# A change to a kernel

A Trainium2 kernel in raw Bass. Each change is traced through the code before it is run; then its result is given, and at the end why.

## The inputs

The reference program's inputs, by name, type and shape:

~~~text
x: float32 [8, 112, 256]
ctx_1024: float32 [8, 375, 256]
condB_tau: float32 [8]
fside_BxS2_0: float32 [8, 375]
condB_pt: float32 [8]
_lenS2: int32 [8]
L0_xcond_Wq: float32 [256, 256]
L0_xcond_bq: float32 [256]
L0_xcond_Wk: float32 [256, 256]
L0_xcond_bk: float32 [256]
L0_xcond_Wv: float32 [256, 256]
L0_xcond_bv: float32 [256]
L0_xcond_Wo: float32 [256, 256]
L0_xcond_bo: float32 [256]
L0_ffn_w1: float32 [1024, 256]
L0_ffn_conv_w: float32 [1024, 1, 3]
L0_ffn_conv_b: float32 [1024]
L0_ffn_w2: float32 [256, 1024]
L1_xcond_W_a: float32 [256, 256]
L1_xcond_W_c: float32 [256, 512]
L1_ffn_W1: float32 [8, 256, 1024]
L1_ffn_b1: float32 [8, 1024]
L1_ffn_W2: float32 [8, 1024, 256]
L1_ffn_b2: float32 [8, 256]
L1_ffn_Wr: float32 [256, 8]
L1_ffn_br: float32 [8]
~~~

## The kernel

This version passes the check below. Parts that the changes do not touch are left out, as marked.

~~~python
import concourse.bass as bass
from concourse import mybir
from contextlib import ExitStack, nullcontext
def pixart_block(nc, A, out):
    fp32 = mybir.dt.float32
    bf16 = mybir.dt.bfloat16
    i32 = mybir.dt.int32
    ALU = mybir.AluOpType
    ACT = mybir.ActivationFunctionType
    X = mybir.AxisListType.X
    B, T, D = A["x"].shape
    L = A["ctx_1024"].shape[1]
    NH, DK = 16, 16
    KT = 3
    LT = L // KT
    DC = D // 128
    HM = NH // DC
    HG = 4
    NG = NH // HG
    F0 = A["w1T"].shape[1] // DC
    M0 = F0 // 128
    NE, _, F1 = A["L1_ffn_W1"].shape
    M1 = F1 // 128
    FB = F1 + D
# ... lines 25 to 27 left out
    TERMS = [(0, 0), (0, 1), (0, 2), (1, 0), (1, 1), (2, 0)]
    KS = 16 * len(TERMS)
    KD = KS + 3
    KX = KD + 3
# ... lines 32 to 35 left out
    with ctx:
        def sb(name, shape, dt=fp32):
            return ctx.enter_context(nc.sbuf_tensor(name, shape, dt))
        def sem(name):
            return ctx.enter_context(nc.semaphore(name))
        def dram(name, shape, dt=fp32):
            return nc.dram_tensor(name, shape, dt).ap()
        d_k = [dram(f"d_k{i}", [DC, 3, 128, L], bf16) for i in range(2)]
        d_q = [dram(f"d_q{i}", [DC, 3, 128, T], bf16) for i in range(2)]
        d_nm = [dram(f"d_nm{i}", [3 * NH, T], bf16) for i in range(2)]
        d_delta = dram("d_delta", [B, 3, L], bf16)
        d_mask = dram("d_mask", [B, 3 * L])
        d_x3 = dram("d_x3", [B, T, D])
        d_xn3 = dram("d_xn3", [B, T, D])
        d_eb = dram("d_eb", [3, NE, FB], bf16)
        XW = 2 * D + 2
        d_xs = dram("d_xs", [NB * 128, XW])
        EW = DC * F1 + M1 * D
        W = sb("W", [128, NE, EW])
        late = W[:, :, :].rearrange("p e n -> p (e n)")
        LATE0 = 3 * EW
        taken = [LATE0]
        def carve(words):
            a = taken[0]
# ... lines 60 to 67 stand in the diff
        kr = carve(DC * L).rearrange("p (m l) -> p m l", m=DC)
# ... lines 69 to 74 stand in the diff
        WvT = sb("WvT", [128, DC, D])
        WoT = sb("WoT", [128, DC, D])
        WcT = sb("WcT", [128, 2 * DC, D])
        Wa = sb("Wa", [128, DC, D])
        w1T = sb("w1T", [128, DC, F0], bf16)
        w2T = sb("w2T", [128, M0, D], bf16)
        C_ID, C_BQ, C_BK, C_BV, C_CW, C_CB, C_WR, C_TAU, C_BO, C_BR, C_END = CONST_COLS
        consts = sb("consts", [128, C_END])
        idf = consts[:, C_ID:C_BQ]
        bq = consts[:, C_BQ:C_BK]
        bk = consts[:, C_BK:C_BV]
        bv = consts[:, C_BV:C_CW]
        cw = consts[:, C_CW:C_CB].rearrange("p (m j) -> p m j", j=3)
        cb = consts[:, C_CB:C_WR]
        Wr = consts[:, C_WR:C_TAU].rearrange("p (k e) -> p k e", e=NE)
        tau = consts[:, C_TAU:C_BO]
        bo_b = consts[0:T, C_BO:C_BR]
        br_b = consts[0:T, C_BR:C_END]
        bk4 = sb("bk4", [128, DC])
        idb = sb("idb", [128, 128], bf16)
        onesf = sb("onesf", [128, 128])
        onesb = sb("onesb", [128, 128], bf16)
# ... lines 97 to 105 stand in the diff
        hold = sb("hold", [128, HOLD])
        used = [0]
        def hb(rows, *dims, dt=fp32):
            n = 1
            for d in dims:
                n *= d
            words = n if dt == fp32 else (n + 1) // 2
            a = used[0]
            used[0] += words
            assert used[0] <= HOLD, used[0]
            v = hold[0:rows, a:a + words]
            if dt != fp32:
                v = v.bitcast(dt)
            if len(dims) == 2:
                v = v.rearrange("p (a b) -> p a b", a=dims[0])
            if len(dims) == 3:
                v = v.rearrange("p (a b c) -> p a b c", a=dims[0], b=dims[1])
# ... lines 123 to 127 left out
        qt3 = hb(128, DC, 3, T, dt=bf16)
        x0 = [hb(T, D) for i in range(2)]
        x0b = [hb(T, D) for i in range(2)]
        osb = hb(128, HG * T)
        on = hb(T, D)
        onT = hb(128, DC, T)
        x1 = hb(T, D)
        xn = hb(T, D)
        xq = hb(T, D, dt=bf16)
        xqT = hb(128, DC, T, dt=bf16)
        amc = hb(128, T)
        cxT = [None] * 4
        for n in range(4):
            cxT[(B + n) % 4] = hb(128, DC, L)
        FREE = used[0] - DC * L
        cx_t = hb(LT, KT, D)
        x2 = hb(T, D)
# ... lines 145 to 151 stand in the diff
        xn2T = hb(128, DC, T)
        tT = hb(128, DC, T)
        cT = hb(128, DC, T)
        thx = hb(T, D)
        scr = hb(T, L)
        big = W[:, NE - 1, :]
        hs = big[:, 0:M0 * (T + 2)].rearrange("p (m t) -> p m t", m=M0)
        yc = big[:, 1024:1024 + M0 * T].rearrange("p (m t) -> p m t", m=M0)
        th = big[:, 2048:2048 + M0 * T].rearrange("p (m t) -> p m t", m=M0)
        hq = big[:, 3072:3072 + M0 * T // 2].bitcast(bf16).rearrange("p (m t) -> p m t", m=M0)
        stB = big[:, 1920:1920 + T]
        dg = big[0:T, 2944:2944 + T]
        used[0] = 0
        xall = hb(T, B, XW)
        w8 = hb(T, B, NE)
        thr, cmp1 = (hb(128, NE, NB - NE + 1) for _ in range(2))
        jix = hb(128, NB, NE - 1)
# ... lines 169 to 171 left out
        assert used[0] <= FREE
# ... lines 173 to 177 left out
        oh, m_d3, m_e3, base = (hb(T, B, NE) for _ in range(4))
# ... lines 179 to 181 left out
        nblk, bs = (hb(128, NE) for _ in range(2))
# ... lines 183 to 188 left out
        ebt = w2T[0:3 * NE, :, :].rearrange("p m d -> p (m d)")[:, 0:FB]
        lgall = sb("lgall", [T, B, NE])
        mx = sb("mx", [T, NH])
        rs = sb("rs", [T, NH])
        nr = sb("nr", [T, NH])
        nm = sb("nm", [T, 3, NH], bf16)
        nmT = sb("nmT", [3 * NH, T], bf16)
# ... lines 196 to 220 left out
        wscl_made = sem("wscl_made")
        win_loaded = sem("win_loaded")
        mask_written = sem("mask_written")
# ... lines 224 to 246 left out
        exp_done = sem("exp_done")
        f_ps = sem("f_ps")
        g_made = sem("g_made")
        gauss_made = sem("gauss_made")
        gelu_done = sem("gelu_done")
        h1_ps = sem("h1_ps")
        hT_ps = sem("hT_ps")
        hT_sb = sem("hT_sb")
        h_evac = sem("h_evac")
        h_ps = sem("h_ps")
        hq_ready = sem("hq_ready")
        idents = sem("idents")
        iota_made = sem("iota_made")
        k_evac = sem("k_evac")
        k_ps = sem("k_ps")
        k_written = sem("k_written")
        kh_made = sem("kh_made")
# ... lines 264 to 269 stand in the diff
        m_e = sem("m_e")
        m_iota = sem("m_iota")
        m_oh = sem("m_oh")
        m_slots = sem("m_slots")
        msk_loaded = sem("msk_loaded")
        mx_done = sem("mx_done")
        mx_loaded = sem("mx_loaded")
        nmT_ps = sem("nmT_ps")
        nmT_sb = sem("nmT_sb")
        nm_loaded = sem("nm_loaded")
        nm_ready = sem("nm_ready")
        nm_written = sem("nm_written")
        o_evac = sem("o_evac")
        on_ready = sem("on_ready")
        ones_made = sem("ones_made")
        oT_ps = sem("oT_ps")
        onT_ps = sem("onT_ps")
# ... lines 287 to 309 left out
        filled = sem("filled")
# ... lines 311 to 346 left out
        ln_rstd = [sem(f"ln_rstd{i}") for i in range(4)]
# ... lines 348 to 358 left out
        def _(sp):
            def rows(b):
                if b >= 2:
                    sp.wait_ge(x0b_ready, b - 1)
                if b >= 1:
                    sp.wait_ge(xn0_ready, b)
                sp.dma_start(x0[b % 2][:, :], A["x"][b]).then_inc(x_loaded, 16)
            @batch
            def p_ctx(b):
                if b >= 4:
                    sp.wait_ge(v_ps, b - 3)
                    sp.wait_ge(sc_ps, b - 3)
                sp.dma_start(cxT[b % 4][:, :, :], A["ctxT"][b]).then_inc(cxT_loaded[b % 4], 16)
            @batch
            def p_rows(b):
                if b > 0:
                    rows(b)
            @batch
            def p_stackk(b):
# ... lines 378 to 385 stand in the diff
                for lo, n in ((0, 3), (48, 2), (80, 1)):
                    sp.dma_start(kst[b % 2][lo:lo + 16 * n].rearrange("p (m h) l -> p m (h l)", m=DC), src[0:16 * n]).then_inc(kst_loaded, 16)
                sp.dma_start(kst[b % 2][KS:KD], d_delta[b].unsqueeze(1).to_broadcast([3, NH, L])).then_inc(kst_loaded, 16)
            @batch
            def p_stackq(b):
                sp.wait_ge(qt3_ready, b + 1)
                sp.dma_start(d_q[b % 2].rearrange("m t p l -> p (m t) l"), qt3.rearrange("p m t l -> p (m t) l")).then_inc(q_written, 16)
                sp.wait_ge(q_written, 16 * (b + 1))
                src = d_q[b % 2].rearrange("m t (d h) l -> (t d) m (h l)", h=HM)
                for r, (tq, _) in enumerate(TERMS):
                    sp.dma_start(qst[b % 2][16 * r:16 * r + 16].rearrange("p (m h) l -> p m (h l)", m=DC),
                         src[16 * tq:16 * tq + 16]).then_inc(qst_loaded, 16)
            @batch
            def a_stack(b):
                sp.wait_ge(nmT_sb, b + 1)
                sp.dma_start(d_nm[b % 2], nmT[:, :]).then_inc(nm_written, 16)
                sp.wait_ge(nm_written, 16 * (b + 1))
                sp.dma_start(qst[b % 2][KD:KX].rearrange("p h t -> p (h t)"), d_nm[b % 2].rearrange("(t h) n -> t (h n)", t=3)).then_inc(nm_loaded, 16)
            @batch
            def u_cx(b):
                if b >= 1:
                    sp.wait_ge(c_ps, b)
                sp.dma_start(cx_t[:, :, :], A["ctx_1024"][b].rearrange("(k p) d -> p k d", p=LT)).then_inc(cxt_loaded, 16)
            @batch
            def u_mask(b):
                if b == 0:
                    sp.wait_ge(mask_written, 16)
# ... lines 413 to 416 left out
            def store(b):
                sp.wait_ge(x3_ready, b + 1)
                sp.dma_start(d_x3[b], x3).then_inc(x3_stored, 16)
                sp.wait_ge(xn3_ready, b + 1)
                sp.dma_start(d_xn3[b], xm[:, :]).then_inc(xn3_stored, 16)
            @batch
            def u_store(b):
                if b < B - 1:
                    store(b)
            @batch
            def w_mask(b):
                if b == 0:
                    sp.wait_ge(gauss_made, 1)
                    sp.dma_start(d_mask, prep8[:, 3:6, :].rearrange("b k l -> b (k l)")).then_inc(mask_written, 16)
            @batch
            def w_eb(b):
                if b == 0:
# ... lines 434 to 440 stand in the diff
            rows(0)
            p_ctx(0)
            sp.dma_start(WkT[:, :, :, :], A["WkT"]).then_inc(wk_loaded, 16)
# ... lines 444 to 455 stand in the diff
                if i >= 3:
                    p_ctx(i + 1)
                w_eb(i)
                p_rows(i + 2)
                u_mask(i - 1)
# ... lines 461 to 468 stand in the diff
            sp.dma_start(ebt, d_eb.rearrange("t e f -> (t e) f")).then_inc(ebt_loaded, 16)
            sp.wait_ge(x3_stored, 16 * (B - 1))
            sp.wait_ge(xn3_stored, 16 * (B - 1))
            sp.dma_start(xall[:, 0:B - 1, 0:D], d_xn3[0:B - 1].rearrange("b t d -> t b d")).then_inc(mx_loaded, 16)
            sp.dma_start(xall[:, 0:B - 1, D:2 * D], d_x3[0:B - 1].rearrange("b t d -> t b d")).then_inc(mx_loaded, 16)
            store(B - 1)
            sp.wait_ge(x3_stored, 16 * B)
            sp.dma_start(xall[:, B - 1, D:2 * D], d_x3[B - 1]).then_inc(mx_loaded, 16)
            sp.wait_ge(xn3_stored, 16 * B)
            sp.dma_start(xall[:, B - 1, 0:D], d_xn3[B - 1]).then_inc(mx_loaded, 16)
            sp.wait_ge(scattered, 16 * B)
            sp.wait_ge(sel_ready, 1)
            total = blocks(sp)
            for j in range(NB):
                with filled_block(sp, total, j - 1):
                    if j >= 4:
                        sp.wait_ge(y_sb, j - 3)
                    sp.dma_start(xsb[:, j % 4, :], d_xs[128 * j:128 * j + 128, :]).then_inc(xs_loaded[j % 4], 16)
        @block.tensor
        def _(pe):
            def mm(o, l, r, start, stop):
                return pe.matmul(o, lhsT=l, rhs=r, start=start, stop=stop, skip_group_check=True)
            def tr(o, i, ident):
                n = i.shape[0]
                return pe.transpose(o, i, ident[0:n, 0:n])
            @batch
            def w_sum(b):
                if b == 0:
                    pe.wait_ge(ones_made, 1)
                    pe.wait_ge(wsum_made, 2)
                    mm(pU[:, 0:2], onesf[:, :], wsum[:, :], True, True).then_inc(prep_ps, 1)
            @batch
# ... lines 501 to 506 stand in the diff
            @batch
            def p_cxT(b):
                if b == 0:
                    pe.wait_ge(const_loaded, 16)
                if b >= 1:
                    pe.wait_ge(q_evac, b)
                if b >= 1:
                    pe.wait_ge(v_evac, b)
                pe.wait_ge(xn0_ready, b + 1)
                for k in range(DC):
                    last = tr(pAB[:, k, 384:384 + T], xn0[:, 128 * k:128 * k + 128], idf)
                last.then_inc(xn0T_ps, 1)
            @batch
            def p_k(b):
                if b == 0:
                    pe.wait_ge(wk_loaded, 16)
                pe.wait_ge(cxT_loaded[b % 4], 16 * (b // 4 + 1))
                pe.wait_ge(xn0T_sb, b + 1)
                for m in range(DC):
                    for k in range(DC):
                        last = mm(pAB[:, m, 0:L], WkT[:, k, m, :], cxT[b % 4][:, k, :], k == 0, k == DC - 1)
                last.then_inc(k_ps, 1)
            @batch
            def p_vq(b):
                if b == 0:
                    pe.wait_ge(wqv_loaded, 32)
                pe.wait_ge(k_evac, b + 1)
                for t in range(KT):
                    for k in range(DC):
                        last = mm(pAB[0:LT, t // 2, (t % 2) * D:(t % 2) * D + D], cxT[b % 4][:, k, LT * t:LT * t + LT],
                                  WvT[:, k, :], k == 0, k == DC - 1)
                last.then_inc(v_ps, 1)
                for m in range(DC):
                    for k in range(DC):
                        last = mm(pAB[:, 1, D + T * m:D + T * m + T], WqT[:, k, m, :], xn0T[:, k, :], k == 0, k == DC - 1)
                last.then_inc(q_ps, 1)
# ... lines 543 to 548 stand in the diff
                    pe.wait_ge(exp_done, KT * NG * b - 2 + h)
                if h >= 3:
                    pe.wait_ge(mx_done, NH * b + h - 2)
                mm(pS[h % 3][0:T, 0:L], qst[b % 2][0:KD, h, :], kst[b % 2][0:KD, h, :], True, True).then_inc(s_ps, 1)
            @batch
            def a_max(b):
                pe.wait_ge(nm_ready, b + 1)
                if b >= 1:
                    pe.wait_ge(o_evac, b)
                tr(pOb[0:3 * NH, 0:T], nm[:, :, :].rearrange("p t h -> p (t h)"), idb).then_inc(nmT_ps, 1)
            @batch
            def a_scoresT(b, g):
                if g == 0:
                    pe.wait_ge(nm_loaded, 16 * (b + 1))
                for t in range(KT):
                    n = KT * g + t
                    if n >= 3:
                        pe.wait_ge(exp_done, KT * NG * b + n - 2)
                    for j in range(HG):
                        last = mm(pS[n % 3][0:LT, T * j:T * j + T], kst[b % 2][0:KX, HG * g + j, LT * t:LT * t + LT],
                                  qst[b % 2][0:KX, HG * g + j, :], True, True)
# ... lines 570 to 651 left out
            def u_sc(b):
                pe.wait_ge(t_sb, b + 1)
                for k in range(DC):
                    last = mm(pU[0:T, 0:L], tT[:, k, :], cxT[b % 4][:, k, :], k == 0, k == DC - 1)
# ... lines 656 to 685 left out
                for k in range(DC):
                    last = mm(pU[0:T, 256:256 + NE], cT[:, k, :], Wr[:, k, :], k == 0, k == DC - 1)
                last.then_inc(r_ps, 1)
            for i in range(-1, B + 3):
                t_down(i - 3)
                a_scoresT(i - 2, 3)
                p_cxT(i)
                a_pv(i - 2, 2)
                u_xn2T(i - 3)
                a_pv(i - 2, 3)
                u_t(i - 3)
                t_oT(i - 2)
                u_sc(i - 3)
                a_scores(i - 1, 0)
                t_onT(i - 2)
                a_scores(i - 1, 1)
                a_scores(i - 1, 2)
# ... lines 703 to 714 stand in the diff
                a_scores(i - 1, 10)
                t_h(i - 2, 0)
                for n in range(11, 14):
                    a_scores(i - 1, n)
                t_h(i - 2, 1)
                a_scores(i - 1, 14)
                a_scores(i - 1, 15)
                a_max(i - 1)
                u_c(i - 3)
                u_wc(i - 3)
                a_scoresT(i - 1, 0)
                t_amcT(i - 2)
                a_scoresT(i - 1, 1)
                a_pv(i - 1, 0)
                a_scoresT(i - 1, 2)
                t_dg2(i - 2)
                a_pv(i - 1, 1)
                u_router(i - 3)
            pe.wait_ge(filled, 1)
# ... lines 734 to 770 left out
            def e_down(j):
# ... lines 772 to 774 left out
                mm(pO[:, 0:D], selx[:, j, :], ebt[:, F1:FB], True, False)
# ... lines 776 to 799 left out
        def _(act):
            def copy(dst, src):
                return act.activation(dst, src, ACT.Copy)
            def load_expert(e):
                act.dma_start(W[:, e, 0:DC * F1].rearrange("p (k f) -> p k f", k=DC),
                              A["L1_ffn_W1"][e].rearrange("(k p) f -> p k f", p=128)).then_inc(w_loaded, 16)
                act.dma_start(W[:, e, DC * F1:EW].rearrange("p (m d) -> p m d", m=M1),
                              A["L1_ffn_W2"][e].rearrange("(m p) d -> p m d", p=128)).then_inc(w_loaded, 16)
            act.dma_start(consts[:, :], A["consts"]).then_inc(const_loaded, 16)
            for i, (n, cols) in enumerate((("L1_ffn_b1", slice(0, F1)), ("L1_ffn_b2", slice(F1, FB)))):
                act.dma_start(ebn[:, cols], A[n]).then_inc(eb_loaded, 16)
            act.dma_start(WqT[:, :, :, :], A["WqT"]).then_inc(wqv_loaded, 16)
            act.dma_start(WvT[:, :, :], A["WvT"]).then_inc(wqv_loaded, 16)
            act.dma_start(WoT[:, :, :], A["WoT"]).then_inc(wlate_loaded, 16)
            act.dma_start(WcT[:, :, :], A["WcT"]).then_inc(wlate_loaded, 16)
            act.dma_start(Wa[:, :, :], A["L1_xcond_W_a"].rearrange("(m p) d -> p m d", p=128)).then_inc(wlate_loaded, 16)
            @batch
            def w_gauss(b):
                if b == 0:
                    act.wait_ge(mask_made, 1)
                    act.activation(prep8[:, 5, :], prep8[:, 2, :], ACT.Exp, scale=-1.0 / 128.0).then_inc(gauss_made, 1)
            @batch
            def w_cast(b, n):
                if b == 0:
                    act.wait_ge(qclip, n + 1)
                    dst = (w1T[:, :, :].rearrange("p k f -> p (k f)"), w2T[:, :, :].rearrange("p m d -> p (m d)"))[n]
                    act.activation(dst, qw_a[n], ACT.Copy, bias=-MAGIC).then_inc(quant, 1)
# ... lines 827 to 852 left out
            def p_kf(b):
                if b == 0:
                    act.wait_ge(bk4_made, 1)
                act.wait_ge(k_ps, b + 1)
                if b >= 1:
                    act.wait_ge(kr_made, b)
                for m in range(DC):
                    last = act.activation(kf[:, m, :], pAB[:, m, 0:L], ACT.Identity, bias=bk4[:, m:m + 1], scale=0.25)
                last.then_inc(k_evac, 1)
                act.wait_ge(k_evac, b + 1)
                if b >= 1:
                    act.wait_ge(k_written, 16 * b)
                copy(kt3[:, :, 0, :], kf).then_inc(kh_made, 1)
            @batch
            def p_km(b):
                act.wait_ge(kr_made, b + 1)
                copy(kt3[:, :, 1, :], kr).then_inc(km_made, 1)
            @batch
            def p_v(b):
# ... lines 872 to 878 stand in the diff
                    last = copy(vaug[b % 2][0:LT, t, :, 0:DK],
                                pAB[0:LT, t // 2, (t % 2) * D:(t % 2) * D + D].rearrange("p (h c) -> p h c", c=DK))
                last.then_inc(v_evac, 1)
            @batch
            def p_qh(b):
                act.wait_ge(q_evac, b + 1)
                if b >= 1:
                    act.wait_ge(q_written, 16 * b)
                copy(qt3[:, :, 0, :], qf[:, :, :]).then_inc(qh_made, 1)
            @batch
            def p_qm(b):
                act.wait_ge(qr_made, b + 1)
                copy(qt3[:, :, 1, :], qr[:, :, :]).then_inc(qm_made, 1)
            @batch
            def a_exp(b, g):
                for t in range(KT):
                    n = KT * g + t
# ... lines 896 to 957 left out
                    act.wait_ge(c_ps, b)
                copy(alT[:, :, :], pU[0:LT, 0:KT * T].rearrange("p (k t) -> p k t", k=KT)).then_inc(alT_sb, 1)
            @batch
            def u_c(b):
                act.wait_ge(c_ps, b + 1)
                if b >= 1:
                    act.wait_ge(r_ps, b)
                copy(cT[:, :, :], pU[:, 0:DC * T].rearrange("p (k t) -> p k t", k=DC)).then_inc(c_sb, 1)
            @batch
            def u_thx(b):
                act.wait_ge(wc_ps, b + 1)
                if b >= 1:
                    act.wait_ge(x3_ready, b)
                act.activation(thx[:, :], pU[0:T, 0:D], ACT.Tanh).then_inc(thx_ready, 1)
            @batch
            def u_router(b):
                act.wait_ge(xn3T_ps, b + 1)
# ... lines 975 to 985 stand in the diff
                u_e(i - 3)
                p_kf(i)
# ... lines 988 to 994 stand in the diff
                t_tanh(i - 2, 0)
                t_tanh(i - 2, 1)
                u_thx(i - 3)
                a_exp(i - 1, 0)
                a_exp(i - 1, 1)
                p_v(i)
# ... lines 1001 to 1006 stand in the diff
            act.wait_ge(m_d, 1)
            act.activation(m_e3, m_d3, ACT.Exp).then_inc(m_e, 1)
            act.wait_ge(sel_ready, 1)
            total = blocks(act)
            for j in range(NB):
                with filled_block(act, total, j):
                    for n in range(2):
                        act.wait_ge(h1_ps, 2 * j + n + 1)
                        if j >= 2:
                            act.wait_ge(hT_ps, 2 * (j - 2) + n + 1)
                        act.activation(hx[:, j % 2, 512 * n:512 * n + 512], ps[:, 2 * (j % 2) + n, :], ACT.Gelu)\
                           .then_inc(gelu_done, 1)
        @block.gpsimd
        def _(pool):
            pool.memset(onesf[:, :], 1.0)
            pool.memset(onesb[:, :], 1.0)
            pool.memset(tri, 1.0)
            pool.memset(expo[:, :], -0.5).then_inc(ones_made, 1)
            pool.iota(prep8[:, 1, :], [[1, L]], base=0, channel_multiplier=0, allow_small_or_imprecise_dtypes=True)\
                .then_inc(iota_made, 1)
            pool.wait_ge(ones_made, 1)
            pool.affine_select(out=tri, in_=tri, compare_op=ALU.is_gt, fill=0.0, base=0,
                               pattern=[[1, T]], channel_multiplier=-1).then_inc(filled, 1)
# ... lines 1030 to 1048 stand in the diff
                    if n == 0:
                        pool.wait_ge(eb_loaded, 32)
                        pool.tensor_copy(eb3[:, 0, :], ebn).then_inc(eb_step, 1)
                    if n == 1:
                        pool.wait_ge(eb_step, 1)
                        pool.tensor_tensor(ebn, ebn, eb3[:, 0, :], ALU.subtract).then_inc(eb_step, 1)
                    if n == 2:
                        pool.wait_ge(eb_step, 2)
                        pool.tensor_copy(eb3[:, 1, :], ebn).then_inc(eb_step, 1)
                    if n == 3:
                        pool.wait_ge(eb_step, 3)
                        pool.tensor_tensor(eb3[:, 2, :], ebn, eb3[:, 1, :], ALU.subtract).then_inc(eb_made, 1)
            @batch
            def rstd_of(b, which):
                pool.wait_ge(ln_in[which], b + 1)
                pool.tensor_tensor(rstd[:, which:which + 1], ve[:, which:which + 1], expo[0:T, :], ALU.pow)\
                    .then_inc(ln_rstd[which], 1)
            @batch
# ... lines 1067 to 1092 left out
                pool.tensor_tensor(x0b[b % 2][:, :], x0[b % 2][:, :], bo_b[:, :], ALU.add).then_inc(x0b_ready, 1)
            @batch
            def u_x3(b):
                if b == 0:
                    pool.wait_ge(zeroed, 16)
                pool.wait_ge(thx_ready, b + 1)
                if b >= 1:
                    pool.wait_ge(x3_stored, 16 * b)
                pool.tensor_tensor(x3, x2[:, :], thx[:, :], ALU.add).then_inc(x3_ready, 1)
            for i in range(-1, B + 3):
                u_x3(i - 3)
                w_fill(i, 2)
                w_fill(i, 3)
                rstd_of(i - 3, 3)
                p_qr(i)
                rstd_of(i + 1, 0)
                p_ql(i)
                rstd_of(i - 2, 2)
# ... lines 1111 to 1117 stand in the diff
            pool.wait_ge(x2_ready, B)
            pool.iota(w8, [[0, B], [-1, NE]], base=NE, channel_multiplier=0, allow_small_or_imprecise_dtypes=True)
            pool.iota(thr, [[0, NE], [128, NB - NE + 1]], base=0, channel_multiplier=0, allow_small_or_imprecise_dtypes=True)
            pool.iota(jix, [[1, NB], [0, NE - 1]], base=0, channel_multiplier=0, allow_small_or_imprecise_dtypes=True)
            pool.iota(earlier, [[1, NE], [-1, NE]], base=0, channel_multiplier=0, allow_small_or_imprecise_dtypes=True)
            pool.iota(ecol, [[0, 1]], base=0, channel_multiplier=1, allow_small_or_imprecise_dtypes=True)
            pool.iota(xall[:, :, XW - 1], [[-T, B]], base=NT, channel_multiplier=-1, allow_small_or_imprecise_dtypes=True)\
                .then_inc(m_iota, 1)
            pool.wait_ge(m_slots, 1)
            pool.wait_ge(mx_loaded, 64)
            pool.wait_ge(zeroed, 16)
            for b in range(B):
                pool.indirect_dma_start(d_xs, bass.IndirectOffsetOnAxis(ap=mi[:, b:b + 1], axis=0), xall[:, b, :], None)\
                    .then_inc(scattered, 16)
            pool.wait_ge(sel_ready, 1)
            total = blocks(pool)
            for j in range(NB):
# ... lines 1135 to 1142 left out
        def _(dve):
# ... lines 1144 to 1153 left out
            step(ts(prep8[:, 2, :], prep8[:, 0, :], 0.25, None, ALU.mult, ALU.bypass))
            step(dve.tensor_copy(prepb[:, 0, :], prep8[:, 2, :]))
            step(tt(prep8[:, 2, :], prep8[:, 2, :], prepb[:, 0, :], ALU.subtract))
            step(dve.tensor_copy(prepb[:, 1, :], prep8[:, 2, :]))
            tt(prepb[:, 2, :], prep8[:, 2, :], prepb[:, 1, :], ALU.subtract).then_inc(delta_made, 1)
# ... lines 1159 to 1162 left out
            def w_mask(b):
                if b == 0:
                    dve.wait_ge(win_loaded, 32)
                    dve.wait_ge(iota_made, 1)
                    dve.wait_ge(delta_made, 1)
                    step(dve.tensor_copy(prepc[:, 1:2], prepi[:, :]))
                    step(ts(prepc[:, 2:3], prepc[:, 0:1], 16.0, 0.0, ALU.subtract, ALU.max))
                    step(ts(prepc[:, 3:4], prepc[:, 0:1], 16.0, prepc[:, 1:2], ALU.add, ALU.min))
                    step(ts(prep8[:, 3, :], prep8[:, 1, :], prepc[:, 2:3], None, ALU.is_ge, ALU.bypass))
                    step(dve.scalar_tensor_tensor(prep8[:, 3, :], prep8[:, 1, :], prepc[:, 3:4], prep8[:, 3, :], ALU.is_le, ALU.mult))
                    step(ts(prep8[:, 4, :], prep8[:, 3, :], 1.0, 1e9, ALU.subtract, ALU.mult))
                    step(ts(prep8[:, 2, :], prep8[:, 1, :], prepc[:, 0:1], None, ALU.subtract, ALU.bypass))
                    tt(prep8[:, 2, :], prep8[:, 2, :], prep8[:, 2, :], ALU.mult).then_inc(mask_made, 1)
            @batch
            def w_sum(b, i):
                if b == 0 and i < 2:
                    dve.wait_ge(f_loaded, 32)
                    dve.tensor_reduce(wsum[:, i:i + 1], nat_f[i], X, ALU.add, apply_absolute_value=True).then_inc(wsum_made, 1)
                if b == 0 and i == 2:
                    dve.wait_ge(prep_ps, 1)
                    step(ts(wscl[:, 0, :], pU[:, 0:2], 1.0 / (F0 * D), 1e-5, ALU.mult, ALU.max))
                    dve.reciprocal(wscl[:, 1, :], wscl[:, 0, :]).then_inc(wscl_made, 1)
            @batch
            def w_bo(b):
                if b == 0:
                    dve.wait_ge(prep_ps, 2)
                    tt(bo_b[:, :], bo_b[:, :], pU[0:T, 0:D], ALU.add).then_inc(bo_made, 1)
            @batch
            def w_quant(b, i, part):
                if b == 0:
                    if part == 0:
                        dve.wait_ge(wscl_made, 1)
                        step(ts(qw_a[i], nat_f[i], wscl[:, 1, i:i + 1], MAGIC, ALU.mult, ALU.add))
                    if part == 1:
                        ts(qw_a[i], qw_a[i], MAGIC + 1.0, MAGIC - 1.0, ALU.min, ALU.max).then_inc(qclip, 1)
# ... lines 1198 to 1201 left out
            def ln(x, which, b, o):
                dve.wait_ge(ln_rstd[which], b + 1)
# ... lines 1204 to 1223 left out
            def a_max(b, h):
                dve.wait_ge(s_ps, NH * b + h + 1)
                dve.tensor_reduce(mx[:, h:h + 1], pS[h % 3][0:T, 0:L], X, ALU.max).then_inc(mx_done, 1)
            @batch
            def a_neg(b):
                dve.wait_ge(mx_done, NH * (b + 1))
# ... lines 1230 to 1236 left out
            def a_nmT(b):
# ... lines 1238 to 1240 left out
                dve.tensor_copy(nmT[:, :], pOb[0:3 * NH, 0:T]).then_inc(nmT_sb, 1)
            @batch
            @batch
            def t_norm(b):
                dve.wait_ge(oT_ps, b + 1)
                heads = pC[0:T, :].rearrange("t (h c) -> t h c", h=NH)
# ... lines 1247 to 1250 left out
                tt(on[:, :].rearrange("t (h d) -> t h d", h=NH), heads[:, :, 0:DK],
                   rs[:, :].unsqueeze(2).to_broadcast([T, NH, DK]), ALU.mult).then_inc(on_ready, 1)
# ... lines 1253 to 1342 left out
            def u_sc(b):
# ... lines 1344 to 1347 left out
                step(tt(scr, pU[0:T, 0:L], msk[:, 0, :], ALU.mult))
# ... lines 1349 to 1361 left out
                dve.wait_ge(x3_ready, b + 1)
                ln_stats(x3, 3)
            @batch
            def u_ln3(b):
                ln(x3, 3, b, xm[:, :]).then_inc(xn3_ready, 1)
            @batch
            def u_lg(b):
                dve.wait_ge(r_ps, b + 1)
                tt(lgall[:, b, :], pU[0:T, 256:256 + NE], br_b[:, :], ALU.add).then_inc(lg_ready, 1)
            for i in range(-1, B + 3):
                t_x2(i - 3)
                u_stats(i - 3)
                u_ln(i - 3)
                t_norm(i - 2)
                u_sc(i - 3)
                for n in range(0, 3):
                    a_max(i - 1, n)
# ... lines 1379 to 1399 stand in the diff
                t_h(i - 2, 1)
                a_nmT(i - 1)
                t_conv(i - 2, 0)
                t_conv(i - 2, 1)
                t_silu(i - 2, 0)
                p_q(i)
                t_silu(i - 2, 1)
                t_amax(i - 2)
                u_stats3(i - 3)
                t_q2(i - 2)
                p_stats(i + 1)
# ... lines 1411 to 1417 stand in the diff
            step(ts(erow, ecol, float(NE), -float(NE), ALU.is_ge, ALU.mult))
            step(tt(erow, ecol, erow, ALU.add))
            step(ts(ecol, ecol, 2.0 * NE, -float(NE), ALU.is_ge, ALU.mult))
            step(tt(erow, ecol, erow, ALU.add))
            dve.wait_ge(lg_ready, B)
            def bc(x):
                return x.unsqueeze(2).to_broadcast([T, B, NE])
            step(dve.tensor_reduce(m_g[:, 0, :], lgall[:, :, :], X, ALU.max))
            step(tt(oh, lgall[:, :, :], bc(m_g[:, 0, :]), ALU.is_equal))
            step(tt(oh, oh, w8, ALU.mult))
            step(dve.tensor_reduce(m_g[:, 1, :], oh, X, ALU.max))
            step(tt(oh, oh, bc(m_g[:, 1, :]), ALU.is_equal))
            dve.tensor_copy(ohb, oh).then_inc(m_oh, 1)
            tt(m_d3, lgall[:, :, :], bc(m_g[:, 0, :]), ALU.subtract).then_inc(m_d, 1)
            dve.wait_ge(cnt_ps, 1)
            step(tt(cmp1, pC[:, B * NE:B * NE + NE].unsqueeze(2).to_broadcast([128, NE, NB - NE + 1]), thr, ALU.is_gt))
            step(dve.tensor_reduce(nblk, cmp1, X, ALU.add))
# ... lines 1435 to 1486 left out
def kernel(**inputs):
    import numpy as _np
# ... lines 1489 to 1492 left out
    arrays, aps = {}, {}
    for name in _INS:
        a = _np.ascontiguousarray(inputs[name])
        arrays[f"in_{name}"] = a
        aps[name] = nc.dram_tensor(f"in_{name}", a.shape, _mybir.dt.from_np(a.dtype), kind="ExternalInput").ap()
    f = {n: _np.asarray(a) for n, a in inputs.items()}
    def heads(a):
        return a.reshape(2, 8, 16, -1).transpose(0, 2, 1, 3).reshape(256, -1)
    def chunks(a):
        return a.reshape(-1, 128, a.shape[-1]).transpose(1, 0, 2)
    cols = [_np.eye(128, dtype=_np.float32), chunks(heads(f["L0_xcond_bq"])), chunks(heads(f["L0_xcond_bk"])),
            chunks(f["L0_xcond_bv"].reshape(-1, 1)), chunks(f["L0_ffn_conv_w"].reshape(1024, 3)),
            chunks(f["L0_ffn_conv_b"].reshape(-1, 1)), chunks(f["L1_ffn_Wr"]), _np.tile(f["condB_tau"], (128, 1)),
            _np.tile(f["L0_xcond_bo"], (128, 1)), _np.tile(f["L1_ffn_br"], (128, 1))]
    laid = {"consts": _np.concatenate([c.reshape(128, -1) for c in cols], axis=1),
            "WqT": chunks(heads(f["L0_xcond_Wq"]).T).reshape(128, 2, 2, 128),
            "WkT": chunks(heads(f["L0_xcond_Wk"]).T).reshape(128, 2, 2, 128),
# ... lines 1510 to 1515 stand in the diff
        aps[name] = nc.dram_tensor(f"in_{name}", a.shape, _mybir.dt.from_np(a.dtype), kind="ExternalInput").ap()
    out = nc.dram_tensor("out_x", inputs["x"].shape, _mybir.dt.float32, kind="ExternalOutput").ap()
    pixart_block(nc, aps, out)
    r = _run(nc, [arrays], core_ids=[0])
    return r.results[0]["out_x"]
~~~

## The check

Each version is built for the chip and then run in the instruction-level simulator with its race detector on. The run must end, and the outputs must be finite and agree with the reference within bounds. A version can fail by a data race, a semaphore race, a deadlock, NaN or inf, wrong values, a read of memory that it has not written, or a refusal by the build. The simulator fills memory that was never written with NaN and refuses most reads of bytes that still belong to an earlier tile.

## Change 1, to the kernel above

~~~diff
--- before.py
+++ after.py
@@ -60,8 +60,10 @@
             taken[0] += words
             assert taken[0] <= (NE - 1) * EW
             return late[:, a:a + words]
-        kst = [carve(NH * L // 2).bitcast(bf16).rearrange("p (h l) -> p h l", h=NH) for _ in range(2)]
-        qst = [carve(NH * T // 2).bitcast(bf16).rearrange("p (h t) -> p h t", h=NH) for _ in range(2)]
+        kst32 = [carve(NH * L // 2) for _ in range(2)]
+        qst32 = [carve(NH * T // 2) for _ in range(2)]
+        kst = [t.bitcast(bf16).rearrange("p (h l) -> p h l", h=NH) for t in kst32]
+        qst = [t.bitcast(bf16).rearrange("p (h t) -> p h t", h=NH) for t in qst32]
         pexp = [carve(KT * HG * T).rearrange("p (k n) -> p k n", k=KT) for _ in range(2)]
         vaug = [carve(KT * NH * 32).rearrange("p (k h c) -> p k h c", k=KT, h=NH) for _ in range(2)]
         kf = carve(DC * L).rearrange("p (m l) -> p m l", m=DC)
@@ -69,6 +71,7 @@
         kt3 = carve(3 * DC * L // 2).bitcast(bf16).rearrange("p (m t l) -> p m t l", t=3, m=DC)
         nat_f = [W[:, 2, i * 2048:(i + 1) * 2048] for i in range(2)]
         qw_a = [W[:, 1, i * 2048:(i + 1) * 2048] for i in range(2)]
+        ebn = W[0:NE, 0, 0:FB]
         eb3 = W[0:NE, 0, 2048:2048 + 3 * FB // 2].bitcast(bf16).rearrange("e (t f) -> e t f", t=3)
         WqT = sb("WqT", [128, DC, DC, 128])
         WkT = sb("WkT", [128, DC, DC, 128])
@@ -97,9 +100,6 @@
         expo = sb("expo", [128, 1])
         wsum = sb("wsum", [128, 2])
         wscl = sb("wscl", [128, 2, 2])
-        spare = kst[1][0:B].rearrange("p h l -> p (h l)")
-        prep8 = spare[:, 0:12 * L].bitcast(fp32).rearrange("p (k l) -> p k l", k=6)
-        prepb = spare[:, 12 * L:15 * L].rearrange("p (k l) -> p k l", k=3)
         prepi = sb("prepi", [B, 1], i32)
         prepc = sb("prepc", [B, 5])
         HOLD = 12752
@@ -145,7 +145,9 @@
         zero = hb(128, D + 1)
         x3 = zero[0:T, 0:D]
         xm = hb(T, D)
-        ebn = hold[0:NE, used[0]:used[0] + FB]
+        spare = hold[0:B, used[0]:used[0] + 8 * L]
+        prep8 = spare[:, 0:6 * L].rearrange("p (k l) -> p k l", k=6)
+        prepb = spare[:, 6 * L:8 * L].bitcast(bf16)[:, 0:3 * L].rearrange("p (k l) -> p k l", k=3)
         msk = hb(T, 3, L)
         al = hb(T, L)
         alT = hb(LT, KT, T)
@@ -264,6 +266,7 @@
         km_made = sem("km_made")
         kr_made = sem("kr_made")
         kst_loaded = sem("kst_loaded")
+        ones_loaded = sem("ones_loaded")
         kt3_ready = sem("kt3_ready")
         lg_ready = sem("lg_ready")
         m_d = sem("m_d")
@@ -378,8 +381,6 @@
                 sp.wait_ge(kt3_ready, b + 1)
                 sp.dma_start(d_k[b % 2].rearrange("m t p l -> p (m t) l"), kt3.rearrange("p m t l -> p (m t) l")).then_inc(k_written, 16)
                 sp.wait_ge(k_written, 16 * (b + 1))
-                if b == 1:
-                    sp.wait_ge(mask_written, 16)
                 if b >= 2:
                     sp.wait_ge(st_ps, 12 * (b - 1))
                 src = d_k[b % 2].rearrange("m t (d h) l -> (t d) m (h l)", h=HM)
@@ -434,7 +435,7 @@
                     sp.wait_ge(eb_made, 1)
                     sp.dma_start(d_eb.rearrange("t e f -> e t f"), eb3).then_inc(eb_written, 16)
                     sp.wait_ge(eb_written, 16)
-                    sp.wait_ge(filled, 4)
+                    sp.wait_ge(filled, 3)
                     n = NB * XW // (D + 1)
                     sp.dma_start(d_xs.rearrange("(p j) w -> p (j w)", p=128).rearrange("p (n w) -> p n w", n=n),
                                  zero.unsqueeze(1).to_broadcast([128, n, D + 1])).then_inc(zeroed, 16)
@@ -444,12 +445,14 @@
             sp.dma_start(prep8[:, 0, :], A["fside_BxS2_0"]).then_inc(prep_loaded, 16)
             sp.dma_start(prepc[:, 0:1], A["condB_pt"].unsqueeze(1)).then_inc(win_loaded, 16)
             sp.dma_start(prepi[:, :], A["_lenS2"].unsqueeze(1)).then_inc(win_loaded, 16)
+            for i in range(2):
+                sp.dma_start(kst32[i][KD:KX], A["ones"][:, 0:NH * L // 2]).then_inc(ones_loaded, 16)
+                sp.dma_start(qst32[i][KS:KD], A["ones"][:, 0:NH * T // 2]).then_inc(ones_loaded, 16)
             for i, n in enumerate(("w1T", "w2T")):
                 sp.dma_start(nat_f[i], A[n]).then_inc(f_loaded, 16)
             sp.wait_ge(delta_made, 1)
             sp.dma_start(d_delta, prepb[:, :, :]).then_inc(delta_written, 16)
             sp.wait_ge(delta_written, 16)
-            sp.wait_ge(filled, 2)
             for i in range(-1, B + 3):
                 if i < 2:
                     p_ctx(i + 2)
@@ -461,8 +464,8 @@
                 a_stack(i)
                 p_stackk(i + 1)
                 u_store(i - 2)
-                w_mask(i + 1)
                 p_stackq(i + 1)
+                w_mask(i)
                 u_cx(i - 1)
             sp.wait_ge(x2_ready, B)
             sp.wait_ge(eb_written, 16)
@@ -501,6 +504,7 @@
             def w_bo(b):
                 if b == 0:
                     pe.wait_ge(wlate_loaded, 16 * 3)
+                    pe.wait_ge(wscl_made, 1)
                     for k in range(DC):
                         last = mm(pU[0:T, 0:D], bv[:, k:k + 1].to_broadcast([128, T]), WoT[:, k, :], k == 0, k == DC - 1)
                     last.then_inc(prep_ps, 1)
@@ -543,6 +547,8 @@
             @batch
             def a_scores(b, h):
                 if h == 0:
+                    if b == 0:
+                        pe.wait_ge(ones_loaded, 64)
                     pe.wait_ge(kst_loaded, 64 * (b + 1))
                     pe.wait_ge(qst_loaded, 96 * (b + 1))
                 if b >= 1 and h < 3:
@@ -703,12 +709,12 @@
                 t_oproj(i - 2)
                 p_k(i)
                 a_scores(i - 1, 3)
-                w_bo(i - 1)
-                w_sum(i)
+                w_sum(i - 1)
                 for n in range(4, 8):
                     a_scores(i - 1, n)
                 p_vq(i)
                 a_scores(i - 1, 8)
+                w_bo(i - 1)
                 t_xqT(i - 2)
                 u_alT(i - 3)
                 a_scores(i - 1, 9)
@@ -872,7 +878,7 @@
                 act.wait_ge(q_ps, b + 1)
                 act.wait_ge(q_evac, b + 1)
                 if b == 0:
-                    act.wait_ge(filled, 3)
+                    act.wait_ge(filled, 2)
                 if b >= 2:
                     act.wait_ge(pv_ps, NG * (b - 1))
                 for t in range(KT):
@@ -975,11 +981,9 @@
                 copy(cT[:, :, :], pU[:, 0:DC * T].rearrange("p (k t) -> p k t", k=DC)).then_inc(xn3T_sb, 1)
             for i in range(-1, B + 3):
                 t_osb(i - 2)
-                w_cast(i - 1, 0)
                 u_t(i - 3)
                 t_onT(i - 2)
                 w_last(i - 3)
-                w_cast(i - 1, 1)
                 w_early(i - 2)
                 w_late(i - 2)
                 p_cxT(i)
@@ -988,7 +992,6 @@
                 p_km(i)
                 t_xqT(i - 2)
                 u_alT(i - 3)
-                w_gauss(i)
                 t_center(i - 2, 0)
                 t_center(i - 2, 1)
                 u_c(i - 3)
@@ -1001,6 +1004,9 @@
                 p_qh(i)
                 u_router(i - 3)
                 p_qm(i)
+                w_gauss(i)
+                w_cast(i - 1, 0)
+                w_cast(i - 1, 1)
                 a_exp(i - 1, 2)
                 a_exp(i - 1, 3)
                 u_xn2T(i - 2)
@@ -1030,19 +1036,14 @@
             @batch
             def w_fill(b, n):
                 if b == 0:
-                    pool.wait_ge(filled, n)
-                    if n == 1:
-                        pool.wait_ge(ln_rstd[0], 1)
-                        for i in range(2):
-                            pool.memset(kst[i][96:128, :, :], 1.0)
-                            last = pool.memset(qst[i][96:128, :, :], 1.0)
+                    pool.wait_ge(filled, n - 1)
                     if n == 2:
                         for i in range(2):
                             last = pool.memset(vaug[i][:, :, :, :], 1.0)
                     if n == 3:
                         last = pool.memset(zero, 0.0)
                     last.then_inc(filled, 1)
-                    pool.wait_ge(filled, n + 1)
+                    pool.wait_ge(filled, n)
             @batch
             def w_eb(b, n):
                 if b == 0:
@@ -1111,7 +1112,6 @@
                 rstd_of(i - 1, 1)
                 for n in range(0, 4):
                     w_eb(i, n)
-                w_fill(i + 1, 1)
                 p_kr(i + 1)
                 p_kl(i + 1)
                 p_x0b(i)
@@ -1379,21 +1379,20 @@
                 t_x1(i - 2)
                 for n in range(3, 6):
                     a_max(i - 1, n)
-                for n in range(0, 3):
-                    w_sum(i, n)
-                w_mask(i)
                 t_xq(i - 2)
-                w_bo(i - 1)
-                w_quant(i, 0, 0)
+                w_sum(i - 1, 2)
+                w_quant(i - 1, 0, 0)
+                w_quant(i - 1, 0, 1)
                 u_al(i - 3)
                 for n in range(6, 10):
                     a_max(i - 1, n)
-                w_quant(i, 0, 1)
+                w_bo(i - 1)
                 a_max(i - 1, 10)
                 t_h(i - 2, 0)
                 for n in range(11, 14):
                     a_max(i - 1, n)
-                w_quant(i, 1, 0)
+                w_quant(i - 1, 1, 0)
+                w_quant(i - 1, 1, 1)
                 a_max(i - 1, 14)
                 a_max(i - 1, 15)
                 a_neg(i - 1)
@@ -1411,7 +1410,9 @@
                 u_ln3(i - 3)
                 t_hq(i - 2)
                 p_ln(i + 1)
-                w_quant(i, 1, 1)
+                w_mask(i)
+                w_sum(i, 0)
+                w_sum(i, 1)
                 u_lg(i - 3)
             dve.wait_ge(m_iota, 1)
             step(ts(earlier, earlier, 0.0, None, ALU.is_gt, ALU.bypass))
@@ -1510,6 +1511,7 @@
             "WvT": chunks(f["L0_xcond_Wv"].T), "WoT": chunks(f["L0_xcond_Wo"].T), "WcT": chunks(f["L1_xcond_W_c"].T),
             "w1T": chunks(f["L0_ffn_w1"].T).reshape(128, -1), "w2T": chunks(f["L0_ffn_w2"].T).reshape(128, -1),
             "ctxT": f["ctx_1024"].transpose(0, 2, 1).reshape(8, 2, 128, 375).transpose(0, 2, 1, 3)}
+    laid["ones"] = _np.full((3, 3000), 0x3F803F80, _np.uint32).view(_np.float32)
     for name, a in laid.items():
         a = _np.ascontiguousarray(a)
         arrays[f"in_{name}"] = a
~~~

### Trace

1. Hunks in order.
- `kst`/`qst` become bf16 views of new fp32 handles `kst32`/`qst32`, with the same carve order and sizes.
- `ebn` moves from `hold` to `W[0:NE, 0, 0:FB]`.
- `prep8`/`prepb` leave `kst[1]` for a raw `hold` slice of 8*L words under `msk`, `al` and what follows.
- New semaphore `ones_loaded`. SP drops the `mask_written` wait in `p_stackk(1)`. `filled` thresholds become 3 (sp), 2 (act) and, in Pool's `w_fill`, `n - 1` and then `n`; SP's `filled, 2` is gone.
- Four DMAs from `A["ones"]` write kst rows 99:102 and qst rows 96:99. PE waits `ones_loaded, 64`.
- SP `w_mask` now runs at i=0 after `p_stackq(1)`.
- PE `w_sum` and `w_bo` both run at i=1, on `pU`; `w_bo` waits `wscl_made`.
- ACT gauss and casts move later. Pool loses fill step 1. DVE moves `w_sum`, `w_mask` and `w_quant`. The host adds `ones`.

2. Ones rows. TERMS has six entries, so KS=96, KD=99, KX=102. L=375 and NH=16 give NH*L//2 = 3000, the whole width of the host array (3, 3000). 0x3F803F80 holds two bf16 1.0. Source and destination are both fp32, so the SP DMA does not cast. Delta goes to kst[96:99] and nm to qst[99:102], disjoint from the ones rows. `mm` reads 0:KD and 0:KX, and every row has a writer. Rows 102 to 127 are no longer filled, but the printed reads stop at KX. Four DMAs give exactly 64, so the wait needs all of them; later PE reads follow it in PE's stream. `aps[name]` for `ones` is made by the `laid` loop.

3. `ebn` in W. F1=1024 (two 512 halves of `hx`) and D=256 give FB=1280, EW=4096. `ebn` takes 0:1280 and `eb3` takes 2048:3968, disjoint. `nat_f` is slot 2 and `qw_a` slot 1. Can `load_expert(0)` overwrite `ebn` too early? The caller's wait is in left-out lines. But `load_expert` issues both halves together and the second covers `eb3`, so the call must already be protected for `eb3`; `eb_made` is raised only by the last Pool op that reads `ebn`, and the `d_eb` DMA waits on it. No new requirement arises.

4. `spare` in `hold`. Its words 0:1125 lie under `msk` and are prep8 rows 0 to 2; 1125:1500 lie under `al`; then come `alT`, `xn2T`, `tT`, `cT`, `thx`, `scr`. Those later buffers take 2131 + 9T words against 3000, so any shortfall is small, and the old `ebn` slice also ran over this area. Lines 123 to 127 are not printed, so no full total can be formed. Views: 2L words as bf16 are 1500, sliced to 1125 = 3*L, which fits. Partitions start at 0.

5. Is prep8 still live when `msk` lands? `u_mask(0)` on SP at i=1 waits `mask_written, 16`. That DMA waited `gauss_made`, which waited `mask_made`, after all DVE reads of rows 0 to 2. The delta DMA of `prepb` was waited through `delta_written` before the loop. `msk` is safe.

6. `xn2T` may lie under prep8 rows 3 to 5, which the mask DMA reads. ACT's `u_xn2T(0)` comes after PE's `u_xn2T(0)` at i=3. PE passed `a_scoresT(1, 0)` late in i=2, which waits `nm_loaded, 32`, issued by SP `a_stack(1)` after `u_mask(0)` had waited `mask_written`. So the mask read is complete first. `tT`, `cT`, `thx` follow later in the same chain, and `u_sc` uses `msk` when it writes `scr`. Whether a left-out earlier line uses `scr` cannot be seen.

7. `filled`. affine_select gives 1; fill 2 waits 1, writes `vaug`, gives 2; fill 3 waits 2, zeroes `zero`, gives 3. `p_v(0)` waits 2 and the zero-fill DMA waits 3. The thresholds match; PE's printed `filled, 1` still covers `tri`.

8. `pU` order. At i=0 the DVE tail makes `wsum_made` 2. At i=1 PE issues scores 0 to 3, then `w_sum` (`prep_ps` 1), then scores 4 to 7. DVE does maxima 0 to 5, then `w_sum(0,2)` reads `pU` and raises `wscl_made`. PE does `p_vq(1)`, score 8 (needs `mx_done` 6, available), and `w_bo` after `wscl_made`, so the overwrite of `pU[0:T, 0:D]` follows the read. DVE does maxima 6 to 9 and then waits `prep_ps` 2. Score 9 needs `mx_done` 7 and score 10 needs 8, both reachable. No cycle, and no bank overlap between the two engines.

9. `bo_made` is now raised later, after maximum 9. Pool's `p_x0b(0)` reads `bo_b`; its wait is left out, but suppose it blocks for `bo_made`. SP then blocks in `rows(2)` on `x0b_ready, 1`. Does DVE's path to `w_bo(0)` need SP or Pool work behind that? Scores of b=0 need kst 64 and qst 96, issued at SP i=-1. `p_vq(1)` needs `k_evac` 2; ACT `p_kf(1)` needs `kr_made` 1 and `k_written` 16, both early. `p_cxT(1)` needs `xn0_ready` 2, served by `rstd_of(1, 0)` at Pool i=0 before `p_x0b(0)`. `cxT_loaded[1]` also comes from i=-1. Nothing closes a cycle.

10. Moved ACT work. `w_gauss(0)` at ACT i=0 waits `mask_made`, from DVE's i=0 tail behind `p_ln(1)`. That needs Pool `rstd_of(1, 0)`, behind `p_qr(0)`, fed by ACT's `p_qh(0)`, which precedes gauss. Sound. `w_cast(0, n)` at i=1 waits `qclip` 1 and 2, both raised by DVE at i=1 before the norms; ACT reaches the casts behind `p_qm(1)`, whose Pool source lies after `p_x0b(0)`, already freed. Casts still precede `w_early(0)` at i=2.

11. SP at i=0 waits `qt3_ready` 2 in `p_stackq(1)` before the mask DMA. That chain uses Pool `p_qr(1)`, `rstd_of(2, 0)` and `p_ql(1)`; x rows 2 were issued earlier in SP i=0. DVE's `p_stats(2)` follows `a_nmT(0)` and `p_q(1)`, which do not need `mask_written`. Open path. The dropped wait in `p_stackk(1)` guarded `kst[1]` against prep8, which no longer lives there.

12. DVE quantisation: part 0 uses `step` before the in-place part 1, and `nat_f` was loaded before the reductions. The order of the same-engine read after write is kept by `step`.

13. Weighing: no printed line yields a fault. The riskiest new access is the `hold` slice under `msk` and `xn2T`; `u_mask(0)`'s wait on `mask_written`, carried to PE by `nm_loaded, 32`, closes it. The remaining risk lies in left-out users of `scr` and the expert-load waits. The forecast is a pass.

Verdict before the run: it passes the check (chance of passing: 82 in 100).

### Result

The version passed the check.

## Why change 1 passed

A near version deadlocked:

~~~text
DeadlockException: Deadlock detected!
simulate(): machine quiescent with 58 timeline(s) still parked — deadlock:
  core 0 I-4380: parked on SemWait { wait: SyncWait { sync_type: semaphore, id: 197, ant_name: Some("st_ps"), wait_mode: sem_ge_imm, wait_value: Some(1), wait_reg: None }, receive_overhead_ns: 8 }
  core 0 I-457: parked on SemWait { wait: SyncWait { sync_type: semaphore, id: 109, ant_name: Some("wscl_made"), wait_mode: sem_ge_imm, wait_value: Some(1), wait_reg: None }, receive_overhead_ns: 29 }
[cut]
~~~

From that version to this one:

~~~diff
--- before.py
+++ after.py
@@ -711,9 +711,9 @@
                 a_scores(i - 1, 3)
                 w_sum(i - 1)
-                w_bo(i - 1)
                 for n in range(4, 8):
                     a_scores(i - 1, n)
                 p_vq(i)
                 a_scores(i - 1, 8)
+                w_bo(i - 1)
                 t_xqT(i - 2)
                 u_alT(i - 3)
@@ -1382,5 +1382,4 @@
                 t_xq(i - 2)
                 w_sum(i - 1, 2)
-                w_bo(i - 1)
                 w_quant(i - 1, 0, 0)
                 w_quant(i - 1, 0, 1)
@@ -1388,4 +1387,5 @@
                 for n in range(6, 10):
                     a_max(i - 1, n)
+                w_bo(i - 1)
                 a_max(i - 1, 10)
                 t_h(i - 2, 0)
~~~

The easiest place to break is the ring between PE and DVE at i=1. In this change PE's `w_bo` has `pe.wait_ge(wscl_made, 1)`. DVE raises `wscl_made` in `w_sum(i - 1, 2)`, behind maxima 0 to 5, and `dve.wait_ge(s_ps, NH * b + h + 1)` makes maxima 4 and 5 need scores 4 and 5.

In the near version PE met `w_bo(i - 1)` right after score 3 and `w_sum(i - 1)`. DVE stops at maximum 4, needing `s_ps` 5, and PE stops before issuing score 4. The message shows I-457 parked on `wscl_made` at 1. It names no engine and no pair; likely this is PE's wait in `w_bo`. The `st_ps` wait is likely downstream.

Here `w_bo(i - 1)` stands after `a_scores(i - 1, 8)`. Score 8 needs `mx_done` 6, given by maxima 0 to 5, so nothing before `w_bo` needs a maximum behind `w_sum`. DVE then runs on: maximum 9 needs score 9, which follows `w_bo` on PE, whose wait is by then met.

The deciding rule is that each engine runs its own instruction stream in order, so a wait blocks the work queued behind it. DVE's own move of `w_bo` looks unnecessary for this ring (not run).

The trace in hindsight. The forecast was right. Step 8 decided it: it places scores 4 to 7 after `w_sum`, gives score 8 `mx_done` 6, and puts `w_bo` behind `wscl_made`. It leaves unsaid that maxima 4 and 5 need scores 4 and 5, and that maximum 9 needs score 9.

One count in step 4 is mislabelled: `alT` to `scr` take 631 + 9T words, and 2131 + 9T is the total with `msk` and `al` (1500 words) included. The comparison with 3000 needs that total, so the conclusion stands.

Steps 3, 4, 6, 9 and 12 rest partly on left-out lines: the expert-load wait, the `hold` total, other users of `scr`, the wait in `p_x0b`, and `step`. The pass settles these for the build and the simulator's checks; it settles nothing about timing on the chip.

To carry over. When a wait is added on one in-order queue and its increment sits behind other work on a second queue, list what that earlier work needs from the first queue and check that all of it is issued before the new wait.
